# A change to a kernel

A Trainium2 kernel in raw Bass. Each change is traced through the code before it is run; then its result is given, and at the end why.

## The inputs

The reference program's inputs, by name, type and shape:

~~~text
x: float32 [4, 1024, 1024]
ctx_1024: float32 [4, 1024, 512]
L0_attn_w_qkv: float32 [1024, 3072]
L0_attn_w_out: float32 [1024, 1024]
L0_xattn_Wq: float32 [128, 512]
L0_xattn_bq: float32 [128]
L0_xattn_Wk: float32 [128, 512]
L0_xattn_bk: float32 [128]
L0_ffn_select_weight: float32 [8, 1024, 8]
L0_ffn_select_mean_diff: float32 [8, 1024]
L0_ffn_imp_center: float32 [8]
L0_ffn_imp_slope: float32 [8]
L0_ffn_lora_update: float32 [8, 1024, 8]
L0_ffn_lora_degen: float32 [8, 1024, 8]
L0_ffn_bias_w: float32 [8, 1024]
L0_ffn_debias_w: float32 [8, 1024]
~~~

## The kernel

This version passes the check below. Parts that the changes do not touch are left out, as marked.

~~~python
from contextlib import ExitStack
import concourse.bass as bass
from concourse import mybir
F32 = mybir.dt.float32
F32R = mybir.dt.float32r
BF16 = mybir.dt.bfloat16
F16 = mybir.dt.float16
I32 = mybir.dt.int32
ALU = mybir.AluOpType
ACT = mybir.ActivationFunctionType
AX_X = mybir.AxisListType.X
P = 128
BATCH, SEQ, DM = 4, 1024, 1024
HEADS, HD = 16, 64
PAIRS = HEADS // 2
TB = SEQ // P
KC = DM // P
CTX, CD = 512, 128
CC = CTX // P
CQ = SEQ // 4
EXPERTS, SEL, LOW = 8, 8, 8
FW = EXPERTS * SEL + EXPERTS * LOW + EXPERTS
GK = EXPERTS * LOW + EXPERTS
GR = GK + 1
HALF = 512
EPS = 1e-5
PARTS = 4
UP_X, UP_A = 2.0 ** 10, 2.0 ** 14
NORM = 2.0 ** -24
Q_OUT = 2.0 ** -17
O_OUT = 2.0 ** -14
MASKED = -2.0 ** 110
LEAST = 2.0 ** -40
PE_BODY = """
# ... lines 35 to 37 left out
DVE_BODY = """
# ... lines 39 to 41 left out
ACT_BODY = """
# ... lines 43 to 45 left out
POOL_BODY = """
    WH2+ H00 H01 H10 H11 H20 H21 H30 H31 H40 H41 H50 H51 WH0++ H60 H61 WH1++ H70 H71
"""
SP_BODY = """
    WD2+ T0 WS0+ T1 WS1+ T2 WS2+ T3 T4 WD0++ T5 T6 WD1++ T7 V+
"""
PE_TAIL = """
    S2 S3 M1- S4 G0 S5 G1 M0 S6 G2 B00 S7 G3 B01 B10 B11 M1 B20 N0 B21 N1 B30 N2 B31 N3 B40 N4 B41 N5 B50 N6 B51 N7
    B60 B61 B70 B71 Z00 Z01 Z10 Z11 Z20 Z21 Z30 F0 Z31 Z40 F1 D0 Z41 Z50 F2 D1 U0 Z51 Z60 F3 D2 U1 Z61 Z70 F4 D3 U2
    Z71 F5 D4 U3 P000+ P001+ P002+ P003+ P010+ P011+ P012+ P013+ F6 D5 U4 P100+ P101+ P102+ P103+ P110+ P111+
    P112+ P113+ F7 D6 U5 P200+ P201+ P202+ P203+ P210+ P211+ P212+ P213+ D7 U6 S0+ S1+ U7
"""
DVE_TAIL = """
    L70- L71- CL21 R0 X1 L00 L01 X2 R1 L10 L11 R2 X3 KL JL0 R3 OL1- X4 L20 L21 QL0 JL1 R4 L30 L31 X5 L40
    L41 QL1 JL2 R5 OL0 X6 L50 L51 R6 QL2 JL3 X7 L60 L61 R7 QL3 RA0 L70 L71 RA1 LB0 OL1 CX0 LL0 LB1 CR0 RA2 CX1 CLO0
    LB2 CR1 CX2 LL1 CLO1 CR2 RA3 CX3 CLO2 LB3 CR3 CX4 CLO3 CR4 RA4 CX5 CLO4 LB4 CR5 CX6 CLO5 CR6 RA5 CX7 CLO6 LB5
    CR7 CLO7 RA6 LB6 AB0+ AB1+ AL0+ RA7 LB7 AL1+
    AB2+ XB0 TB0 LL2 AL2+ AB3+ TL0 LL3 XB1 TB1 AL3+ AB4+ TL1 LL4 XB2 TB2 GA0 AL4+ AB5+ GB0 TL2 LL5 XB3 TB3 GA1
    WLO0 AL5+ AB6+ GB1 TL3 LL6 XB4 TB4 GA2 WLO1 Y0 AL6+ AB7+ GB2 TL4 LL7 XB5 TB5 GA3 WLO2 Y1 AL7+ GB3 TL5 XB6 TB6
    GA4 WLO3 Y2 GB4 TL6 XB7 TB7 GA5 WLO4 Y3 GB5 TL7 CL00+ CL01+ GA6 WLO5 Y4 GB6 CL10+ CL11+ GA7 WLO6 Y5 GB7 CL20+
    CL21+ WLO7 Y6 X0+ Y7
"""
ACT_TAIL = """
    E00 E01 CH21 E10 E11 E20 E21 KH JH0 E30 E31 OH1- QH0 JH1 E40 E41 E50 E51 QH1 JH2 OH0 E60 E61 QH2 JH3 E70 E71
    QH3 LX0 OH1 CE0 LX1 CE1 CE2 CE3 LX2 CE4 CE5 CE6 CE7 AX0+ AX1+ AX2+ TX0 LX3 AX3+ TX1
    LX4 AX4+ TX2 GE0 LX5 AX5+ TX3 GE1 WHI0 LX6 AX6+ TX4 GE2 WHI1 LX7 AX7+ TX5 GE3 WHI2 TX6 GE4 WHI3 TX7 GE5 WHI4
    CH00+ CH01+ GE6 WHI5 CH10+ CH11+ GE7 WHI6 CH20+ WHI7 CH21+
"""
POOL_TAIL = """
    H00 H01 H10 H11 H20 H21 H30 H31 H40 H41 H50 H51 H60 H61 H70 H71 LS0 LH0 CHI0 LS1 CHI1 LH1 LS2 CHI2 CHI3 LS3
    CHI4 CHI5 LS4 CHI6 LS5 CHI7 LS6 AS0+ AS1+ AH0+ LS7
    AH1+ AS2+ LH2 AH2+ TS0 AS3+ TH0 LH3 AH3+ TS1 AS4+ TH1 LH4 AH4+ TS2 AS5+ TH2 LH5 AH5+ TS3 AS6+ TH3 LH6
    AH6+ TS4 AS7+ TH4 LH7 AH7+ TS5 TH5 TS6 TH6 TS7 TH7
"""
SP_TAIL = """
    OI0 OI1 T0 T1 OI2 T2 OI3 JI2 T3 T4 JI3 T5 RI0 T6 RI1 T7 WD0+ WD1+ WD2+ RI2 RI3 CT0 LT0 CT1 RI4
    LT1 RI5 CT2 CT3 RI6 CT4 CT5 RI7 CT6 CT7 AI0+ AI1+ AI2+ AT0+ AT1+ AI3+ LT2 AT2+
    TT0 AI4+ LT3 AT3+ TT1 AI5+ LT4 AT4+ AI6+ TT2 LT5 AT5+ AI7+ TT3 LT6 YO0 AT6+ TT4 LT7 YO1 AT7+ TT5
    YO2 TT6 YO3 TT7 YO4 WD0++ YO5 WD1++ YO6 V+ YO7
"""
PE_START = """
    WC+ P000+ P001+ P002+ P003+ P100+ P101+ P102+ P103+ P200+ P201+ P202+ P203+ CS SC0 P010+ P011+ P012+ P013+
    P110+ P111+ P112+ P113+ WC++ P210+ P211+ P212+ P213+ S0+ S1+
"""
DVE_START = """
# ... lines 91 to 93 left out
ACT_START = """
    AX0+ AX1+ AX2+ WN0+ AX3+ WN1+ AX4+ WN2+ AX5+ AX6+ AX7+ CH00+ CH10+ CH20+ CH01+ WN0++ WN1++ CH11+ WN2++ CH21+ WI0+++ WI1+++
"""
POOL_START = """
    AS0+ AS1+ AH0+ AS2+ AH1+ AS3+ AH2+ AS4+ AH3+ WH0+ AS5+ AH4+ WH1+ AS6+ AH5+ WH2+ AS7+ AH6+ AH7+ CF WH0++ WH1++
"""
SP_START = """
# ... lines 101 to 103 left out
ONCE = {
# ... lines 105 to 128 left out
def steps(text):
    order = []
    for word in text.split():
        name = word.rstrip("+-")
        kind = name.rstrip("0123456789")
        order.append((kind, tuple(int(c) for c in name[len(kind):]), word.count("+") - word.count("-")))
    return order
def decoder_layer(nc, x, w_qkv, w_out, ctx_t, w_ctx, b_ctx, w_ffn, v_ffn, w_up, center, slope, out):
    es = ExitStack()
    with es:
        def sem(name):
            return es.enter_context(nc.semaphore(name))
        def sems(names):
            return [sem(n) for n in names.split()]
        def sb(stack, name, shape, dt=F32):
            return stack.enter_context(nc.sbuf_tensor(name, shape, dt))
# ... lines 145 to 156 left out
        neg_half, bias_c = sizes[:, 101:102], sizes[:, 102:104]
# ... lines 158 to 169 left out
        xt, wo = r1, r1
        o16 = r2[:, :].rearrange("p (t s k q) -> p t s k q", t=TB, s=2, k=KC)
        x1 = r2[:, :].bitcast(F32).rearrange("p (t d) -> p t d", t=TB)
        pt = r3[:, :]
# ... lines 174 to 183 left out
        vn = sb(es, "vn", [P, 2, 2, TB, P], F16)
# ... lines 185 to 189 left out
        pn = sb(es, "pn", [P, 2, 4 * SEQ], F16)
# ... lines 191 to 204 left out
        with ExitStack() as s2:
            wc_raw = sb(s2, "wc_raw", [P, 2, CC, CD])
            wc_hi = sb(s2, "wc_hi", [P, 2, CC, CD], F32R)
            wc_lo = sb(s2, "wc_lo", [P, 2, CC, CD], F32R)
        w16 = sb(es, "w16", [P, 3, 2, KC, P], F16)
        with ExitStack() as s3:
            qk_hi = sb(s3, "qk_hi", [P, 2, SEQ], F32R)
            qk_lo = sb(s3, "qk_lo", [P, 2, SEQ], F32R)
        with ExitStack() as s4:
            ffn_raw = sb(s4, "ffn_raw", [P, KC, FW])
            vec_raw = sb(s4, "vec_raw", [P, KC, 2 * EXPERTS])
            ffn_prod = sb(s4, "ffn_prod", [P, KC, FW])
            up_raw = sb(s4, "up_raw", [GK, DM])
            ones = sb(s4, "ones", [P, P])
        xn3 = sb(es, "xn3", [P, 2, DM])
        t3 = sb(es, "t3", [P, 2, 2, KC, P], F16)
        wo_raw = xn3[:, 0, :]
        wo16 = t3[:, :, :, :, :].rearrange("p i s k t -> p i s (k t)")
        wo_scan = [xn3[:, 0, :]] + [
            t3[:, i, :, :, :].rearrange("p s k t -> p (s k t)").bitcast(F32) for i in range(2)]
        w_pairs = nc.dram_tensor("w_pairs", (3 * PAIRS, P, 2 * KC * P), F16).ap()
        wo_pairs = nc.dram_tensor("wo_pairs", (P, 2, KC, DM), F16).ap()
        ps_s = es.enter_context(nc.psum_tensor("ps_s", [P, 2, DM], F32))
        ps_p = es.enter_context(nc.psum_tensor("ps_p", [P, 2, HALF], F32))
        ps_o = es.enter_context(nc.psum_tensor("ps_o", [P, 2, HALF], F32))
        set_in, set_cst, set_prod, set_mm, set_free, set_split, set_hi = sems(
            "set_in set_cst set_prod set_mm set_free set_split set_hi")
        scan_in = [sem(f"scan_in{s}") for s in range(3)]
        scan_ok, own_ok, own_turn, own_step, own_up, grp_part, grp_turn, grp_step, grp_ok, up_o_ok = sems(
            "scan_ok own_ok own_turn own_step own_up grp_part grp_turn grp_step grp_ok up_o_ok")
        w_in = [sem(f"w_in{s}") for s in range(3)]
        wo_in = sem("wo_in")
        wh_ok, w_ok, woh_ok, wo_ok, wo_ld = sems("wh_ok w_ok woh_ok wo_ok wo_ld")
        w_st = [sem(f"w_st{t}") for t in range(3)]
        w_ld = [sem(f"w_ld{t}") for t in range(3)]
        wo_st = [sem(f"wo_st{s}") for s in range(2)]
        part_ok, ch_ok, c_ok, v_in = sems("part_ok ch_ok c_ok v_in")
        s_ok, peak_ok, low_ok, e_ok, den_ok, r_ok, h_ok, l_ok = sems(
            "s_ok peak_ok low_ok e_ok den_ok r_ok h_ok l_ok")
        t_in = [sem(f"t_in{s}") for s in range(2)]
        m_ok, oh_ok, o_ok = sems("m_ok oh_ok o_ok")
# ... lines 246 to 258 left out
        f_mm, f_read, f_step, f_z, f_e, f_w, f_g, f_x, l_turn, lt_ok, ll_ok, u_mm, y_ok, y_out = sems(
            "f_mm f_read f_step f_z f_e f_w f_g f_x l_turn lt_ok ll_ok u_mm y_ok y_out")
# ... lines 261 to 266 left out
        OF_PAIR = set("WI WN WC WD WS WH WL P CH CL V S X E H L T R M OH OL".split())
        def walk(engine, attend, rest):
# ... lines 269 to 273 left out
            for n in range(BATCH * PAIRS):
                b, p = divmod(n, PAIRS)
                for kind, args, off in (tails if p == PAIRS - 1 else bodies)[engine]:
# ... lines 277 to 284 left out
                    if off == 0:
                        for once, which, back_by in steps(ONCE.get((engine, n, kind + "".join(map(str, args))), "")):
                            rest(once, which, b + back_by)
        def rows(j):
            return slice(HD * j, HD * j + HD)
        def half(h):
            return slice(h * HALF, (h + 1) * HALF)
        def block_of(t):
            return slice(t * P, (t + 1) * P)
        def scores(q):
            base = HALF * (q % 2) if q < PARTS else 0
            return slice(base, base + (q + 1) * P)
        def turn_of(n, t, h):
            return 6 * n + (3 * h + t if n == 0 else 2 * t + h)
        def proj_bank(n, t, h):
            return ps_s[:, 0, half(turn_of(n, t, h) % 2)] if n % PAIRS == 0 else ps_p[:, h, :]
        def raw(n, t):
            if n == 0 or n == 1 and t == 2:
                return first_raw[:, 3 if n else t, :]
            return w_raw[:, t, :] if t < 2 else xn3[:, 1, :]
        def x_in(T):
            return x1[:, T, :] if T < TB else c_probs[:, T % 2, :]
        def junk(n):
            return pt[:, 8 * SEQ:9 * SEQ].rearrange("p (t d) -> p t d", t=TB) if n < 2 else o16[:, :, 0, PAIRS - 1, :]
        def sum_of(n, t):
            c = 8 * t + n if n < 4 or t < 2 else 32 + n - 4
            return squares[:, c:c + 1]
        def scan_sum(e):
            c = 24 + e if e < 8 else 12 + e
            return squares[:, c:c + 1]
        def scale(n, t):
            return up_w[:, 3 * n + t:3 * n + t + 1]
        def sc(n):
            return back[:, n % PAIRS:n % PAIRS + 1]
        def ctx_bank(t):
            return ps_o[:, 1, t * CQ:(t + 1) * CQ]
        def out_bank(i):
            return ps_p[:, :, :].rearrange("p h d -> p (h d)") if i < 2 else ps_s[:, i % 2, :]
        def norm3(i):
            return xn3[:, i % 3, :] if i % 3 < 2 else w_raw[:, 1, :]
        def qk_part(n, t, s, cols):
            return qk16[n % 2][:, (2 * t + s) * SEQ + cols.start:(2 * t + s) * SEQ + cols.stop]
        def pn_part(q, j, s, width):
            at0 = (2 * j + s) * width
            return pn[:, q % 2, at0:at0 + width]
        def probs_part(q, j, width):
            return probs[q % 2][:, j * SEQ:j * SEQ + width]
        def room(q):
            g, i = divmod(q, PARTS)
            return (28 * i, 28) if g else (76 + 12 * i, 12)
        def turned(q):
            at0 = room(q)[0] * P
            return pt[:, at0:at0 + 4 * (q + 1) * P].rearrange("p (a q) -> p a q", q=P)
        def keys_of(g, j, s, kb):
            q, a = max(kb, PARTS * g), 2 * j + s
            at0, step = room(q)
            return bass.AP(pt.tensor, pt.offset + (at0 + a * (q + 1) + kb) * P,
                           [pt.ap[0], [(step + a) * P, PARTS * g + PARTS - q], [1, P]])
        def heads_out(g, s, p):
            return o16[:, PARTS * g:PARTS * g + PARTS, s, p, :]
        def heads_bank(g):
            return ps_o[:, g, :].rearrange("p (t q) -> p t q", q=P)
        with nc.Block() as block:
            @block.sync
            def _(sp):
                def attend(kind, a, n):
# ... lines 351 to 355 left out
                    elif kind == "WS":
                        t, = a
                        if n < PAIRS:
                            sp.wait_ge(w_ok, 3 * n + t + 1)
                            sp.dma_start(w_pairs[3 * n + t], w16[:, t, :, :, :].rearrange("p s c d -> p (s c d)")
                                         ).then_inc(w_st[t], 16)
# ... lines 362 to 370 left out
                            sp.wait_ge(part_ok, 6 * (n - 1) + 2 * t + 2)
                        sp.dma_start(w16[:, t, :, :, :].rearrange("p s c d -> p (s c d)"), w_pairs[3 * (n % PAIRS) + t]
                                     ).then_inc(w_ld[t], 16)
                    elif kind == "T":
                        q, = a
                        sp.wait_ge(l_ok, 2 * (TB * n + q) + 2)
                        if q >= PARTS + 2:
                            sp.wait_ge(m_ok, 2 * n + 1)
                        elif q < PARTS and n > 0:
                            sp.wait_ge(m_ok, 2 * n)
                            if n % PAIRS == 0:
                                sp.wait_ge(xm_ok, n)
                        sp.dma_start_transpose(turned(q), pn[:, q % 2, 0:4 * (q + 1) * P]).then_inc(t_in[q % 2], 16)
                    elif kind == "V":
                        sp.wait_ge(c_ok, 6 * n + 6)
                        if n >= 2:
                            sp.wait_ge(m_ok, 2 * n - 2)
                        sp.dma_start_transpose(vn[:, n % 2, :, :, :].rearrange("p s k d -> p (s k) d"),
                                               vt16[:, :, :].rearrange("p s d -> p (s d)")).then_inc(v_in, 16)
                def constants():
                    sp.dma_start(ffn_raw[:, :, :], w_ffn.rearrange("(k p) c -> p k c", p=P)).then_inc(set_in, 16)
                    sp.dma_start(vec_raw[:, :, :], v_ffn.rearrange("(k p) c -> p k c", p=P)).then_inc(set_in, 16)
                    sp.dma_start(up_raw[:, :], w_up).then_inc(set_in, 16)
                    sp.dma_start(center_b[:, :], center.broadcast_to([P, EXPERTS])).then_inc(set_in, 16)
                    sp.dma_start(slope_b[:, :], slope.broadcast_to([P, EXPERTS])).then_inc(set_in, 16)
                    sp.dma_start(bias_c[:, :], b_ctx).then_inc(set_in, 16)
                def rest(kind, a, b):
                    if kind == "SI":
# ... lines 399 to 408 left out
                    T = TB * b + i
# ... lines 410 to 423 left out
                    elif kind == "VI":
                        if i == 0:
                            sp.wait_ge(scan_ok, 12)
                        else:
                            sp.wait_ge(wo_ok, i)
                        sp.dma_start(wo_raw, w_out[i]).then_inc(wo_in, 16)
                    elif kind == "VS":
                        sp.wait_ge(wo_ok, i + 1)
                        sp.dma_start(wo_pairs[:, :, i, :], wo16[:, i % 2, :, :]).then_inc(wo_st[i % 2], 16)
                    elif kind == "OI":
                        sp.wait_ge(part_ok, 6 * PAIRS * (b + 1))
                        if b == 0:
                            for s in range(2):
                                sp.wait_ge(wo_st[s], 64)
                        sp.dma_start(wo[:, :, 2 * i:2 * i + 2, :].rearrange("p s k d -> p s (k d)"),
                                     wo_pairs[:, :, 2 * i:2 * i + 2, :].rearrange("p s k d -> p s (k d)")
                                     ).then_inc(wo_ld, 16)
                    elif kind == "KI":
                        sp.wait_ge(part_ok, 6 * PAIRS * (b + 1) - 4)
                        sp.dma_start(wc_raw[:, :, :, :], w_ctx).then_inc(k_in, 16)
                    elif kind == "JI":
                        if i >= 2:
                            sp.wait_ge(j_ok, 4 * b + i - 1)
                        elif b == 0:
                            sp.wait_ge(w_ok, 3 * PAIRS)
                        else:
                            sp.wait_ge(y_ok, TB * b)
                        sp.dma_start(ctx_raw[:, i % 2, :, :], ctx_t[b, :, :, i * CQ:(i + 1) * CQ]).then_inc(j_in[i % 2], 16)
                    elif kind == "RI":
                        if i >= 2:
# ... lines 454 to 457 left out
                    elif kind == "CT":
                        sp.wait_ge(n_lo, T + 1)
                        sp.wait_ge(m_ok, 2 * PAIRS * (b + 1))
                        sp.dma_start_transpose(at[:, :, :, :].rearrange("p s k q -> p (s k) q")[:, :, block_of(i)],
                                               cn[:, i % 2, :, :].rearrange("p s d -> p (s d)")
# ... lines 463 to 482 left out
            def _(pe):
                def three(ps, lhs, rhs, ks, start=True, stop=True):
                    for k in ks:
                        (lh, ll), (rh, rl) = lhs(k), rhs(k)
                        pe.matmul(ps, lh, rh, start=start and k == ks[0], stop=False)
                        pe.matmul(ps, lh, rl, start=False, stop=False)
                        mm = pe.matmul(ps, ll, rh, start=False, stop=stop and k == ks[-1])
                    return mm
                def attend(kind, a, n):
# ... lines 492 to 530 left out
                    elif kind == "S":
# ... lines 532 to 549 left out
                        for j in range(2):
                            mm = pe.matmul(ps_s[:, j, to.stop - P:to.stop], ident_bf[:, :], mask_bf[:, :],
                                           start=False, stop=True, skip_group_check=True)
                        mm.then_inc(s_ok, 1)
                    elif kind == "M":
                        g, = a
                        for s in range(2):
                            pe.wait_ge(t_in[s], 16 * (4 * n + 2 * g + 2))
                        pe.wait_ge(v_in, 16 * (n + 1))
                        if n > 0:
# ... lines 560 to 563 left out
                            pe.wait_ge(own_up, n + 3)
                        if n == 2 and g == 1:
                            pe.wait_ge(grp_ok, 2)
                        if p == PAIRS - 1 and g == 1:
                            pe.wait_ge(ql_ok, 8 * b + 8)
                        for kb in range(PARTS * g + PARTS):
                            c = max(kb - PARTS * g, 0) * P
                            for vs, s in ((0, 0), (0, 1), (1, 0)):
                                for j in range(2):
                                    mm = pe.matmul(ps_o[rows(j), g, c:HALF], vn[:, n % 2, vs, kb, rows(j)],
                                                   keys_of(g, j, s, kb), start=kb == 0 and vs == 0 and s == 0,
                                                   stop=kb == PARTS * g + PARTS - 1 and vs == 1)
                        mm.then_inc(m_ok, 1)
                def constants():
                    pe.wait_ge(set_prod, 1)
                    pe.wait_ge(set_cst, 1)
                    for k in range(KC):
                        mm = pe.matmul(ps_p[:, 0, 0:FW], ones[:, :], ffn_prod[:, k, :], start=k == 0, stop=k == KC - 1)
                    mm.then_inc(set_mm, 1)
                def rest(kind, a, b):
                    if kind == "SC":
# ... lines 585 to 590 left out
                        else:
                            pe.wait_ge(o_ok, 4)
                            pe.wait_ge(own_up, 4)
                            for t in range(2):
                                mm = pe.transpose(ps_o[:, 1, block_of(t)], part_max[:, 1 + t:2 + t].broadcast_to([P, P]),
                                                  ident[:, :])
                            mm.then_inc(grp_turn, 1)
                        return
                    if kind == "CS":
# ... lines 600 to 602 left out
                    T = TB * b + i
                    if kind == "G":
# ... lines 605 to 610 left out
                        for t in range(2):
                            three(ctx_bank(t), lambda c: (wc_hi[:, t, c, :], wc_lo[:, t, c, :]),
                                  lambda c: (ctx_hi[:, c, :], ctx_lo[:, c, :]), list(range(CC))).then_inc(g_mm, 1)
                    elif kind == "N":
                        if i == 0:
                            pe.wait_ge(ql_ok, 8 * b + 8)
                            pe.wait_ge(x1_ok, TB * b + 2)
                        else:
                            pe.wait_ge(ce_ok, T)
                        for t in range(2):
                            mm = three(ps_p[:, t, :], lambda c: (qk_hi[:, 0, block_of(i)], qk_lo[:, 0, block_of(i)]),
                                       lambda c: (qk_hi[:, 1, half(t)], qk_lo[:, 1, half(t)]), [0])
                        mm.then_inc(n_mm, 1)
                    elif kind == "B":
                        if h == 0:
                            if i == 0:
                                pe.wait_ge(o_ok, 2 * PAIRS * (b + 1) - 1)
                                pe.wait_ge(wo_ld, 64 * (b + 1))
                                pe.wait_ge(c_ok, 6 * PAIRS * (b + 1))
                            elif i == 1:
                                pe.wait_ge(x1_ok, T)
                            elif i < 4:
                                pe.wait_ge(e_ok, 2 * TB * PAIRS * (b + 1))
                            else:
                                pe.wait_ge(x1_ok, T - 1)
                            if i == PARTS:
                                pe.wait_ge(o_ok, 2 * PAIRS * (b + 1))
                        mm = three(out_bank(i)[:, half(h)], lambda c: (o16[:, i, 0, c, :], o16[:, i, 1, c, :]),
                                   lambda c: (wo[:, 0, c, half(h)], wo[:, 1, c, half(h)]), list(range(KC)))
                        if h == 1:
                            mm.then_inc(out_mm, 1)
                    elif kind == "Z":
                        if h == 0:
                            pe.wait_ge(t2_in, 16 * (T + 1))
                            if i == 0:
# ... lines 646 to 653 left out
                        if h == 1:
                            mm.then_inc(xm_ok, 1)
                    elif kind == "F":
                        pe.wait_ge(t3_in, 16 * (T + 1))
                        if T > 0:
                            pe.wait_ge(f_read, T)
                        three(ps_o[:, 0, 0:FW], lambda c: (t3[:, i % 2, 0, c, :], t3[:, i % 2, 1, c, :]),
                              lambda c: (ffn16[:, 0, c, :], ffn16[:, 1, c, :]), list(range(KC))).then_inc(f_mm, 1)
                    elif kind == "D":
                        pe.wait_ge(f_g, T + 1)
                        if T > 0:
                            pe.wait_ge(ll_ok, T)
                        pe.transpose(ps_o[0:GR, 1, 0:P], low_h[:, i % 2, :], ident[:, :]).then_inc(l_turn, 1)
                    elif kind == "U":
                        pe.wait_ge(ll_ok, T + 1)
                        if i == 0:
                            pe.wait_ge(ce_ok, TB * (b + 1))
                        else:
                            pe.wait_ge(y_ok, T)
                        for t in range(2):
                            mm = three(ps_p[:, t, :], lambda c: (lt_hi[:, :], lt_lo[:, :]),
# ... lines 675 to 678 left out
            def _(act):
# ... lines 680 to 730 left out
                def rest(kind, a, b):
# ... lines 732 to 740 left out
                    T = TB * b + i
# ... lines 742 to 754 left out
                            act.wait_ge(s_ok, TB * (PAIRS * (b + 1) - 1))
                        act.activation(ctx_hi[:, :, :], ctx_raw[:, i % 2, :, :], ACT.Copy).then_inc(jh_ok, 1)
                    elif kind == "QH":
                        act.wait_ge(g_mm, 8 * b + 2 * i + 2)
                        if b == 0 and i == 0:
                            act.wait_ge(wo_ok, KC)
                        for t in range(2):
                            act.activation(qk_hi[:, t, i * CQ:(i + 1) * CQ], ctx_bank(t), ACT.Identity,
                                           bias=bias_c[:, t:t + 1], scale=1.0).then_inc(qh_ok, 1)
                    elif kind == "CE":
                        act.wait_ge(n_low, T + 1)
                        if i < 2:
                            act.wait_ge(s_ok, TB * PAIRS * (b + 1))
                        else:
# ... lines 769 to 771 left out
                    elif kind == "LX":
# ... lines 773 to 775 left out
                        else:
                            for s in range(2):
                                act.wait_ge(t_in[s], 16 * 4 * PAIRS * (b + 1))
                        act.activation(xn2, x1[:, i, :], ACT.Identity, bias=sh2[:, i:i + 1],
                                       scale=rs2[:, i:i + 1]).then_inc(b_xn, 1)
# ... lines 781 to 791 left out
                    elif kind == "WHI":
                        act.wait_ge(l_turn, T + 1)
                        if T > 0:
                            act.wait_ge(u_mm, T)
                        act.activation(lt_hi[:, :], ps_o[0:GR, 1, 0:P], ACT.Copy).then_inc(lt_ok, 1)
                walk("ACT", attend, rest)
            @block.vector
            def _(dve):
                def pair_rest(to, bank, scale, rounded, ok):
                    dve.scalar_tensor_tensor(out=to, in0=bank, scalar=scale, in1=rounded, op0=ALU.mult,
                                             op1=ALU.subtract).then_inc(ok, 1)
                def stats(src, bn, mv, T, ok_bn, ok_mv):
                    for h in range(2):
                        ins = dve.bn_stats(bn[:, T % 2, h, :], src[:, half(h)])
                    ins.then_inc(ok_bn, 1)
                    dve.wait_ge(ok_bn, T + 1)
                    dve.bn_aggr(mv, bn[:, T % 2, :, :].rearrange("p h c -> p (h c)")).then_inc(ok_mv, 1)
# ... lines 809 to 863 left out
                    def then(ins, i):
                        ins.then_inc(step, 1)
                        dve.wait_ge(step, count + i)
# ... lines 867 to 877 left out
                def own_scales(n):
                    c = 3 * n
                    dve.wait_ge(own_turn, n + 1)
                    powers(slice(c, c + 3), (ps_o[:, 1, 0:3 * P], True), own_step, 4 * n)
                    dve.tensor_scalar(up_w[:, c:c + 3], inverse[:, :], 2.0 ** 13, None, ALU.mult)
                    dve.tensor_scalar(sc(n), power[:, c:c + 1], power[:, c + 1:c + 2], 2.0 ** -15, ALU.mult,
                                      ALU.mult)
                    dve.drain().then_inc(own_up, 1)
                    dve.wait_ge(own_up, n + 1)
                def out_sizes():
                    dve.wait_ge(own_ok, 12)
                    dve.wait_ge(scan_ok, 12)
                    dve.tensor_reduce(part_max[:, 1:3], squares[:, 16:32].rearrange("p (g i) -> p g i", i=8), AX_X,
                                      ALU.max).then_inc(grp_part, 1)
                def out_scales():
                    dve.wait_ge(grp_turn, 2)
                    powers(slice(25, 27), (ps_o[:, 1, 0:2 * P], True), grp_step, 4)
                    dve.tensor_copy(up_w[:, 25:26], inverse[:, 0:1])
                    dve.tensor_scalar(up_w[:, 26:27], inverse[:, 1:2], 2.0 ** 13, None, ALU.mult)
                    dve.tensor_scalar(c_out, power[:, 25:26], power[:, 26:27], 2.0 ** -19, ALU.mult, ALU.mult)
                    dve.drain().then_inc(grp_ok, 1)
                    dve.wait_ge(grp_ok, 2)
                def ffn_scale():
                    c = slice(24, 25)
                    dve.wait_ge(grp_turn, 1)
                    powers(c, (ps_p[:, 0, 0:P], False), grp_step, 0)
                    dve.tensor_scalar(up_w[:, c], inverse[:, 0:1], 2.0 ** 13, None, ALU.mult)
                    dve.tensor_scalar(c_ffn, power[:, c], 2.0 ** -23, None, ALU.mult)
                    dve.tensor_scalar(c_ffn2, power[:, c], -2.0 ** -22, None, ALU.mult)
                    dve.drain().then_inc(grp_ok, 1)
                    dve.wait_ge(grp_ok, 1)
                def constants():
                    dve.wait_ge(set_in, 96)
                    for lo_c, hi_c, src in ((0, 64, 0), (64, 128, EXPERTS)):
                        dve.tensor_tensor(
                            ffn_prod[:, :, lo_c:hi_c].rearrange("p k (n s) -> p k n s", s=SEL),
                            ffn_raw[:, :, lo_c:hi_c].rearrange("p k (n s) -> p k n s", s=SEL),
                            vec_raw[:, :, src:src + EXPERTS].unsqueeze(3).broadcast_to([P, KC, EXPERTS, SEL]), ALU.mult)
                    dve.tensor_tensor(ffn_prod[:, :, 128:FW], ffn_raw[:, :, 128:FW], vec_raw[:, :, 0:EXPERTS],
                                      ALU.mult).then_inc(set_prod, 1)
                    dve.tensor_reduce(part_max[:, 0:1], ffn_raw[:, :, :].rearrange("p k c -> p (k c)"), AX_X, ALU.max,
                                      apply_absolute_value=True).then_inc(grp_part, 1)
                    dve.memset(up_hi[EXPERTS * LOW:GR, :].bitcast(F32), 1.0)
                    dve.memset(up_lo[EXPERTS * LOW:GR, :].bitcast(F32), 0.0).then_inc(set_split, 1)
                    dve.wait_ge(set_split, 1)
                    dve.tensor_copy(up_hi[0:GK, :], up_raw[:, :]).then_inc(set_split, 1)
                    dve.wait_ge(set_split, 2)
                    dve.tensor_tensor(up_lo[0:GK, :], up_raw[:, :], up_hi[0:GK, :].bitcast(F32), ALU.subtract)
                    dve.wait_ge(set_mm, 1)
                    dve.tensor_copy(ffn_c[:, :], ps_p[:, 0, 0:FW]).then_inc(set_free, 1)
                def ffn_rest():
                    dve.wait_ge(set_hi, 1)
                    dve.scalar_tensor_tensor(out=ffn16[:, 1, :, :], in0=ffn_raw[:, :, :], scalar=up_w[:, 24:25],
                                             in1=ffn16[:, 0, :, :], op0=ALU.mult, op1=ALU.subtract)
                STEPS = 13
                def gate_step(ins, T, count):
                    ins.then_inc(f_step, 1)
                    dve.wait_ge(f_step, T * STEPS + count)
# ... lines 936 to 972 left out
                def rest(kind, a, b):
                    i, = a if a else (0,)
                    T = TB * b + i
# ... lines 976 to 1000 left out
                    elif kind == "VL":
                        dve.wait_ge(woh_ok, i + 1)
                        pair_rest(wo16[:, i % 2, 1, :], wo_raw, up_o[:, i:i + 1], wo16[:, i % 2, 0, :], wo_ok)
                    elif kind == "KL":
# ... lines 1005 to 1012 left out
                    elif kind == "QL":
                        if b == 0 and i == 0:
                            for s in range(2):
                                dve.wait_ge(wo_st[s], 64)
                        dve.wait_ge(qh_ok, 8 * b + 2 * i + 2)
                        for t in range(2):
                            r = slice(i * CQ, (i + 1) * CQ)
                            dve.scalar_tensor_tensor(out=qk_lo[:, t, r], in0=ctx_bank(t), scalar=bias_c[:, t:t + 1],
                                                     in1=qk_hi[:, t, r].bitcast(F32), op0=ALU.add,
                                                     op1=ALU.subtract).then_inc(ql_ok, 1)
                    elif kind == "CX":
                        c = slice(i, i + 1)
                        dve.wait_ge(n_mm, T + 1)
                        dve.tensor_reduce(c_peak[:, c], ps_p[:, :, :].rearrange("p h d -> p (h d)"), AX_X,
                                          ALU.max).then_inc(n_peak, 1)
                        dve.wait_ge(n_peak, T + 1)
                        dve.tensor_scalar(c_low[:, c], c_peak[:, c], -1.0, None, ALU.mult).then_inc(n_low, 1)
# ... lines 1030 to 1038 left out
                    elif kind == "RA":
                        dve.wait_ge(out_mm, T + 1)
                        dve.wait_ge(xr_in[i % 2], 16 * (T // 2 + 1))
                        dve.scalar_tensor_tensor(out=x1[:, i, :], in0=out_bank(i), scalar=c_out, in1=x_res[:, i % 2, :],
                                                 op0=ALU.mult, op1=ALU.add).then_inc(x1_ok, 1)
                    elif kind == "LB":
                        dve.wait_ge(x1_ok, T + 1)
# ... lines 1046 to 1049 left out
                    elif kind == "XB":
                        dve.wait_ge(xm_ok, T + 1)
                        dve.scalar_tensor_tensor(out=x1[:, i, :], in0=ps_s[:, i % 2, :], scalar=1.0 / (UP_X * UP_A),
                                                 in1=x1[:, i, :], op0=ALU.mult, op1=ALU.add).then_inc(x2_ok, 1)
                    elif kind == "TB":
                        dve.wait_ge(x2_ok, T + 1)
# ... lines 1056 to 1075 left out
            def _(pool):
                def rounded(to, src, scale, ok):
                    pool.tensor_scalar(to, src, scale, 1.0, ALU.mult, ALU.mult).then_inc(ok, 1)
                def sigma(T, mv, ve, rs, sh, ok_mv, ok_ve, ok_rs, ok_sh):
                    pool.wait_ge(ok_mv, T + 1)
                    pool.tensor_scalar(ve, mv[:, 1:2], EPS, UP_X ** -2, ALU.add, ALU.mult).then_inc(ok_ve, 1)
                    pool.wait_ge(ok_ve, T + 1)
                    pool.tensor_tensor(rs, ve, neg_half[:, :], ALU.pow).then_inc(ok_rs, 1)
                    pool.wait_ge(ok_rs, T + 1)
                    pool.tensor_scalar(sh, mv[:, 0:1], rs, -1.0, ALU.mult, ALU.mult).then_inc(ok_sh, 1)
# ... lines 1086 to 1106 left out
                def rest(kind, a, b):
# ... lines 1108 to 1113 left out
                    T = TB * b + i
# ... lines 1115 to 1167 left out
def kernel(x, ctx_1024, L0_attn_w_qkv, L0_attn_w_out, L0_xattn_Wq, L0_xattn_bq, L0_xattn_Wk, L0_xattn_bk,
# ... lines 1169 to 1173 left out
    def by_columns(w, n):
        return np.asarray(w).transpose(1, 0, 2).reshape(DM, n)
# ... lines 1176 to 1193 left out
    args = [nc.dram_tensor(f"in_{n}", a.shape, mybir.dt.from_np(a.dtype), kind="ExternalInput").ap()
            for n, a in arrays.items()]
    out = nc.dram_tensor("out", (BATCH, TB, P, DM), F32, kind="ExternalOutput").ap()
# ... lines 1197 to 1200 left out
~~~

## The check

Each version is built for the chip and then run in the instruction-level simulator with its race detector on. The run must end, and the outputs must be finite and agree with the reference within bounds. A version can fail by a data race, a semaphore race, a deadlock, NaN or inf, wrong values, a read of memory that it has not written, or a refusal by the build. The simulator fills memory that was never written with NaN and refuses most reads of bytes that still belong to an earlier tile. The race detector takes semaphore waits and drains, with what follows from them, as order. Queue order serves between TensorE's matmuls and transposes, except in the row-tile case below; on another engine it does not order a compute instruction's write after an earlier compute instruction's read, whatever the distance. It also counts as data races, when nothing orders them, two engines on one PSUM bank and 32-partition quadrant, reads included; two matmuls from different row tiles of one tiling mode into one bank and quadrant; and two Pool instructions in which different Q7 cores both read or both write the same 16 partitions, the cores being counted from each operand's start partition. A wait on an engine's compute instruction covers its earlier compute instructions. Most reads of SBUF or PSUM bytes last written under another tensor's name are refused, padding included.

## Change 1, to the kernel above

~~~diff
--- before.py
+++ after.py
@@ -56,7 +56,7 @@
     P112+ P113+ F7 D6 U5 P200+ P201+ P202+ P203+ P210+ P211+ P212+ P213+ D7 U6 S0+ S1+ U7
 """
 DVE_TAIL = """
-    L70- L71- CL21 R0 X1 L00 L01 X2 R1 L10 L11 R2 X3 KL JL0 R3 OL1- X4 L20 L21 QL0 JL1 R4 L30 L31 X5 L40
+    L70- L71- CL21 R0 X1 L00 L01 X2 R1 X3 L10 L11 R2 L20 L21 R3 KL JL0 OL1- X4 L30 L31 R4 QL0 JL1 X5 L40
     L41 QL1 JL2 R5 OL0 X6 L50 L51 R6 QL2 JL3 X7 L60 L61 R7 QL3 RA0 L70 L71 RA1 LB0 OL1 CX0 LL0 LB1 CR0 RA2 CX1 CLO0
     LB2 CR1 CX2 LL1 CLO1 CR2 RA3 CX3 CLO2 LB3 CR3 CX4 CLO3 CR4 RA4 CX5 CLO4 LB4 CR5 CX6 CLO5 CR6 RA5 CX7 CLO6 LB5
     CR7 CLO7 RA6 LB6 AB0+ AB1+ AL0+ RA7 LB7 AL1+
@@ -66,7 +66,7 @@
     CL21+ WLO7 Y6 X0+ Y7
 """
 ACT_TAIL = """
-    E00 E01 CH21 E10 E11 E20 E21 KH JH0 E30 E31 OH1- QH0 JH1 E40 E41 E50 E51 QH1 JH2 OH0 E60 E61 QH2 JH3 E70 E71
+    E00 E01 CH21 E10 E11 E20 E21 KH JH0 E30 E31 OH1- E40 E41 QH0 JH1 E50 E51 QH1 JH2 OH0 E60 E61 QH2 JH3 E70 E71
     QH3 LX0 OH1 CE0 LX1 CE1 CE2 CE3 LX2 CE4 CE5 CE6 CE7 AX0+ AX1+ AX2+ TX0 LX3 AX3+ TX1
     LX4 AX4+ TX2 GE0 LX5 AX5+ TX3 GE1 WHI0 LX6 AX6+ TX4 GE2 WHI1 LX7 AX7+ TX5 GE3 WHI2 TX6 GE4 WHI3 TX7 GE5 WHI4
     CH00+ CH01+ GE6 WHI5 CH10+ CH11+ GE7 WHI6 CH20+ WHI7 CH21+
@@ -78,7 +78,7 @@
     AH6+ TS4 AS7+ TH4 LH7 AH7+ TS5 TH5 TS6 TH6 TS7 TH7
 """
 SP_TAIL = """
-    OI0 OI1 T0 T1 OI2 T2 OI3 JI2 T3 T4 JI3 T5 RI0 T6 RI1 T7 WD0+ WD1+ WD2+ RI2 RI3 CT0 LT0 CT1 RI4
+    T0 T1 OI0 T2 T3 OI1 JI2 T4 OI2 JI3 OI3 T5 RI0 T6 RI1 T7 WD0+ WD1+ WD2+ RI2 RI3 CT0 LT0 CT1 RI4
     LT1 RI5 CT2 CT3 RI6 CT4 CT5 RI7 CT6 CT7 AI0+ AI1+ AI2+ AT0+ AT1+ AI3+ LT2 AT2+
     TT0 AI4+ LT3 AT3+ TT1 AI5+ LT4 AT4+ AI6+ TT2 LT5 AT5+ AI7+ TT3 LT6 YO0 AT6+ TT4 LT7 YO1 AT7+ TT5
     YO2 TT6 YO3 TT7 YO4 WD0++ YO5 WD1++ YO6 V+ YO7
@@ -208,16 +208,16 @@
             wc_lo = sb(s2, "wc_lo", [P, 2, CC, CD], F32R)
         w16 = sb(es, "w16", [P, 3, 2, KC, P], F16)
         with ExitStack() as s3:
-            qk_hi = sb(s3, "qk_hi", [P, 2, SEQ], F32R)
-            qk_lo = sb(s3, "qk_lo", [P, 2, SEQ], F32R)
+            qk_pair = sb(s3, "qk_pair", [P, 4, 2, 2, CQ], F32R)
         with ExitStack() as s4:
             ffn_raw = sb(s4, "ffn_raw", [P, KC, FW])
             vec_raw = sb(s4, "vec_raw", [P, KC, 2 * EXPERTS])
             ffn_prod = sb(s4, "ffn_prod", [P, KC, FW])
             up_raw = sb(s4, "up_raw", [GK, DM])
             ones = sb(s4, "ones", [P, P])
-        xn3 = sb(es, "xn3", [P, 2, DM])
-        t3 = sb(es, "t3", [P, 2, 2, KC, P], F16)
+        late = sb(es, "late", [P, 4 * 2 * KC * P], F16)
+        xn3 = late[:, 0:2 * 2 * DM].bitcast(F32).rearrange("p (s d) -> p s d", s=2)
+        t3 = late[:, 2 * 2 * DM:4 * 2 * KC * P].rearrange("p (i s k t) -> p i s k t", i=2, s=2, k=KC)
         wo_raw = xn3[:, 0, :]
         wo16 = t3[:, :, :, :, :].rearrange("p i s k t -> p i s (k t)")
         wo_scan = [xn3[:, 0, :]] + [
@@ -234,7 +234,8 @@
             "scan_ok own_ok own_turn own_step own_up grp_part grp_turn grp_step grp_ok up_o_ok")
         w_in = [sem(f"w_in{s}") for s in range(3)]
         wo_in = sem("wo_in")
-        wh_ok, w_ok, woh_ok, wo_ok, wo_ld = sems("wh_ok w_ok woh_ok wo_ok wo_ld")
+        wh_ok, w_ok, woh_ok, wo_ok = sems("wh_ok w_ok woh_ok wo_ok")
+        wo_ld = [sem(f"wo_ld{i}") for i in range(PARTS)]
         w_st = [sem(f"w_st{t}") for t in range(3)]
         w_ld = [sem(f"w_ld{t}") for t in range(3)]
         wo_st = [sem(f"wo_st{s}") for s in range(2)]
@@ -318,6 +319,12 @@
             return back[:, n % PAIRS:n % PAIRS + 1]
         def ctx_bank(t):
             return ps_o[:, 1, t * CQ:(t + 1) * CQ]
+        def qk_quarter(i, s, t):
+            return qk_pair[:, i, s, t, :]
+        def q_block(i, s):
+            return qk_pair[:, i // 2, s, 0, i % 2 * P:i % 2 * P + P]
+        def k_half(h, s):
+            return qk_pair[:, 2 * h:2 * h + 2, s, 1, :]
         def out_bank(i):
             return ps_p[:, :, :].rearrange("p h d -> p (h d)") if i < 2 else ps_s[:, i % 2, :]
         def norm3(i):
@@ -329,17 +336,26 @@
             return pn[:, q % 2, at0:at0 + width]
         def probs_part(q, j, width):
             return probs[q % 2][:, j * SEQ:j * SEQ + width]
-        def room(q):
+        def room(p, q):
             g, i = divmod(q, PARTS)
-            return (28 * i, 28) if g else (76 + 12 * i, 12)
-        def turned(q):
-            at0 = room(q)[0] * P
-            return pt[:, at0:at0 + 4 * (q + 1) * P].rearrange("p (a q) -> p a q", q=P)
-        def keys_of(g, j, s, kb):
-            q, a = max(kb, PARTS * g), 2 * j + s
-            at0, step = room(q)
-            return bass.AP(pt.tensor, pt.offset + (at0 + a * (q + 1) + kb) * P,
-                           [pt.ap[0], [(step + a) * P, PARTS * g + PARTS - q], [1, P]])
+            if g:
+                return pt, 28 * i, 28
+            if p == PAIRS - 1:
+                return late[:, :], 12 * i + 4 if i else 56, 12
+            return pt, 76 + 12 * i, 12
+        def turned(p, q):
+            where, at0, _ = room(p, q)
+            return where[:, at0 * P:(at0 + 4 * (q + 1)) * P].rearrange("p (a q) -> p a q", q=P)
+        def runs_of(p, g, kb):
+            q = max(kb, PARTS * g)
+            if p == PAIRS - 1 and q == 0:
+                return [(0, 1), (1, PARTS - 1)]
+            return [(q, PARTS * g + PARTS - q)]
+        def keys_of(p, j, s, kb, q, count):
+            a = 2 * j + s
+            where, at0, step = room(p, q)
+            return bass.AP(where.tensor, where.offset + (at0 + a * (q + 1) + kb) * P,
+                           [where.ap[0], [(step + a) * P, count], [1, P]])
         def heads_out(g, s, p):
             return o16[:, PARTS * g:PARTS * g + PARTS, s, p, :]
         def heads_bank(g):
@@ -374,13 +390,21 @@
                     elif kind == "T":
                         q, = a
                         sp.wait_ge(l_ok, 2 * (TB * n + q) + 2)
-                        if q >= PARTS + 2:
+                        if n % PAIRS == PAIRS - 1 and q < PARTS:
+                            if n < PAIRS:
+                                for s in range(2):
+                                    sp.wait_ge(wo_st[s], 64)
+                            else:
+                                sp.wait_ge(y_ok, TB * (n // PAIRS))
+                        elif n % PAIRS == PAIRS - 1:
+                            sp.wait_ge(m_ok, 2 * n)
+                        elif q >= PARTS + 2:
                             sp.wait_ge(m_ok, 2 * n + 1)
                         elif q < PARTS and n > 0:
                             sp.wait_ge(m_ok, 2 * n)
                             if n % PAIRS == 0:
                                 sp.wait_ge(xm_ok, n)
-                        sp.dma_start_transpose(turned(q), pn[:, q % 2, 0:4 * (q + 1) * P]).then_inc(t_in[q % 2], 16)
+                        sp.dma_start_transpose(turned(n % PAIRS, q), pn[:, q % 2, 0:4 * (q + 1) * P]).then_inc(t_in[q % 2], 16)
                     elif kind == "V":
                         sp.wait_ge(c_ok, 6 * n + 6)
                         if n >= 2:
@@ -437,7 +461,7 @@
                                 sp.wait_ge(wo_st[s], 64)
                         sp.dma_start(wo[:, :, 2 * i:2 * i + 2, :].rearrange("p s k d -> p s (k d)"),
                                      wo_pairs[:, :, 2 * i:2 * i + 2, :].rearrange("p s k d -> p s (k d)")
-                                     ).then_inc(wo_ld, 16)
+                                     ).then_inc(wo_ld[i], 16)
                     elif kind == "KI":
                         sp.wait_ge(part_ok, 6 * PAIRS * (b + 1) - 4)
                         sp.dma_start(wc_raw[:, :, :, :], w_ctx).then_inc(k_in, 16)
@@ -567,12 +591,13 @@
                         if p == PAIRS - 1 and g == 1:
                             pe.wait_ge(ql_ok, 8 * b + 8)
                         for kb in range(PARTS * g + PARTS):
-                            c = max(kb - PARTS * g, 0) * P
-                            for vs, s in ((0, 0), (0, 1), (1, 0)):
-                                for j in range(2):
-                                    mm = pe.matmul(ps_o[rows(j), g, c:HALF], vn[:, n % 2, vs, kb, rows(j)],
-                                                   keys_of(g, j, s, kb), start=kb == 0 and vs == 0 and s == 0,
-                                                   stop=kb == PARTS * g + PARTS - 1 and vs == 1)
+                            for q, count in runs_of(p, g, kb):
+                                c = q % PARTS * P
+                                for vs, s in ((0, 0), (0, 1), (1, 0)):
+                                    for j in range(2):
+                                        mm = pe.matmul(ps_o[rows(j), g, c:c + count * P], vn[:, n % 2, vs, kb, rows(j)],
+                                                       keys_of(p, j, s, kb, q, count), start=kb == 0 and vs == s == 0 and q % PARTS == 0,
+                                                       stop=kb == PARTS * g + PARTS - 1 and vs == 1)
                         mm.then_inc(m_ok, 1)
                 def constants():
                     pe.wait_ge(set_prod, 1)
@@ -618,14 +643,13 @@
                         else:
                             pe.wait_ge(ce_ok, T)
                         for t in range(2):
-                            mm = three(ps_p[:, t, :], lambda c: (qk_hi[:, 0, block_of(i)], qk_lo[:, 0, block_of(i)]),
-                                       lambda c: (qk_hi[:, 1, half(t)], qk_lo[:, 1, half(t)]), [0])
+                            mm = three(ps_p[:, t, :], lambda c: (q_block(i, 0), q_block(i, 1)),
+                                       lambda c: (k_half(t, 0), k_half(t, 1)), [0])
                         mm.then_inc(n_mm, 1)
                     elif kind == "B":
                         if h == 0:
                             if i == 0:
                                 pe.wait_ge(o_ok, 2 * PAIRS * (b + 1) - 1)
-                                pe.wait_ge(wo_ld, 64 * (b + 1))
                                 pe.wait_ge(c_ok, 6 * PAIRS * (b + 1))
                             elif i == 1:
                                 pe.wait_ge(x1_ok, T)
@@ -635,8 +659,12 @@
                                 pe.wait_ge(x1_ok, T - 1)
                             if i == PARTS:
                                 pe.wait_ge(o_ok, 2 * PAIRS * (b + 1))
-                        mm = three(out_bank(i)[:, half(h)], lambda c: (o16[:, i, 0, c, :], o16[:, i, 1, c, :]),
-                                   lambda c: (wo[:, 0, c, half(h)], wo[:, 1, c, half(h)]), list(range(KC)))
+                        for g in range(PARTS):
+                            if (i, h) == (0, 0):
+                                pe.wait_ge(wo_ld[g], 16 * (b + 1))
+                            mm = three(out_bank(i)[:, half(h)], lambda c: (o16[:, i, 0, c, :], o16[:, i, 1, c, :]),
+                                       lambda c: (wo[:, 0, c, half(h)], wo[:, 1, c, half(h)]), [2 * g, 2 * g + 1],
+                                       g == 0, g == PARTS - 1)
                         if h == 1:
                             mm.then_inc(out_mm, 1)
                     elif kind == "Z":
@@ -758,8 +786,10 @@
                         act.wait_ge(g_mm, 8 * b + 2 * i + 2)
                         if b == 0 and i == 0:
                             act.wait_ge(wo_ok, KC)
+                        if i == 1:
+                            act.wait_ge(m_ok, 2 * PAIRS * (b + 1) - 1)
                         for t in range(2):
-                            act.activation(qk_hi[:, t, i * CQ:(i + 1) * CQ], ctx_bank(t), ACT.Identity,
+                            act.activation(qk_quarter(i, 0, t), ctx_bank(t), ACT.Identity,
                                            bias=bias_c[:, t:t + 1], scale=1.0).then_inc(qh_ok, 1)
                     elif kind == "CE":
                         act.wait_ge(n_low, T + 1)
@@ -1016,9 +1046,8 @@
                                 dve.wait_ge(wo_st[s], 64)
                         dve.wait_ge(qh_ok, 8 * b + 2 * i + 2)
                         for t in range(2):
-                            r = slice(i * CQ, (i + 1) * CQ)
-                            dve.scalar_tensor_tensor(out=qk_lo[:, t, r], in0=ctx_bank(t), scalar=bias_c[:, t:t + 1],
-                                                     in1=qk_hi[:, t, r].bitcast(F32), op0=ALU.add,
+                            dve.scalar_tensor_tensor(out=qk_quarter(i, 1, t), in0=ctx_bank(t), scalar=bias_c[:, t:t + 1],
+                                                     in1=qk_quarter(i, 0, t).bitcast(F32), op0=ALU.add,
                                                      op1=ALU.subtract).then_inc(ql_ok, 1)
                     elif kind == "CX":
                         c = slice(i, i + 1)
~~~

### Trace

1. The hunks in order.
- DVE_TAIL: X3 moves ahead of L10; L20, L21 and R3 move ahead of KL and JL0; L30, L31 and R4 move ahead of QL0.
- ACT_TAIL: E40 E41 move ahead of QH0 JH1.
- SP_TAIL: the OI loads spread between T0..T5.
- Allocation: `qk_hi`/`qk_lo` become `qk_pair`; `xn3`/`t3` become views of `late`.
- `wo_ld` becomes four semaphores.
- Accessors: `qk_quarter`, `q_block`, `k_half`, `room`, `turned`, `runs_of`, `keys_of`.
- Waits change in T; OI, M, N, B, QH and QL are adapted.

2. Bytes. `late` is 4*2*8*128 = 8192 F16, or 16384 bytes. `xn3` takes elements 0..4095, 2048 in F32, which is 2 x 1024. `t3` takes 4096..8191, and 2*2*8*128 = 4096 fits. The old pair was 8192 + 8192 bytes, so the total is the same. `qk_pair` is 4*2*2*256*4 = 16384, as before. The s4 tensors need 4352+512+4352+4096+512 = 13824 bytes, under 16384. Space is unchanged.

3. Overlap map in 256-byte blocks of `late`. Quarter i of `qk_pair` is blocks 16i..16i+15. For p = 7, `room` gives q=0 blocks 56..59, q=1 16..23, q=2 28..39, q=3 40..55. They are disjoint and leave 0..15 free. Quarter 0 is exactly 0..15, so QH0 and QL0 may write while T0..T3 land. QH1 writes blocks 16..23, with QL1 on 24..31. Its line is `act.wait_ge(m_ok, 2 * PAIRS * (b + 1) - 1)`: at b=0 this is 15, and M0 of n=7 brings m_ok to 2*7+1 = 15. QL1 follows through `qh_ok`. Quarters 2 and 3 come later on the same engines.

4. Key addresses. For the run (1,3), the AP starts at 16 + 2a + kb and steps 12 + a. At q=2 it should be 28 + 3a + kb, which equals 16+2a+kb+12+a. At q=3, 40 + 4a + kb agrees. q=0 has its own run with count 1. For kb=1, q=1 and count 3 give c=128, width 384. For kb=3, count 1 covers 384:512. For g=1, kb=0 gives q=4, c=0, count 4, as before.

5. Does the split of kb=0 break accumulation? The start flag stands on columns 0:128 for each j at vs=s=0. The run on 128:512 has start False. The Trainium skill (PSUM) says the first matmul clears bits of the whole 2 KiB bank over the quadrants written, and a matmul without it overwrites where bits are clear. j=0 takes partitions 0..63 and j=1 64..127, and each start precedes any other write in its quadrants. Columns 128:512 are overwritten at the first product, then added to. Could a group check object? The earlier version closed a group opened at 0:512 with a stop on 384:512 only, so a stop on exactly the opened columns is not what it demands. No printed line shows a refusal.

6. T0..T3 of n=7 drop `m_ok`. Who used those bytes? `wo16` is t3: the new wait is `wo_st[s]` 64 for both s, four stores each of 16, so all eight stores have read it. `raw(7,2)` is `xn3[:, 1, :]`, blocks 16..31, overwritten by T1 and T2. Its last readers are WH2/WL2 of n=7. SP passed V of n=7 (`V+` in the n=6 body), which waits c_ok 48; those parts come from the t=2 projection on `w16`, hence after the raw reads. That orders it. The partly left out attend and ONCE give the inner links.

7. For b=1, n=15: the wait is y_ok 8. Y7 of batch 0 follows U7, D7 and F7, so t3 and xn3 reads are over, and N reads of `qk_pair` are older still. Raw loads are not used for n>=8.

8. T4..T7 of the last pair wait m_ok 2n, that is M1 of the previous pair. They write pt blocks 0..19, 28..51, 56..83, 84..115. M0 of this pair reads `late`, so the dropped 2n+1 wait for q>=6 guards nothing in pt. The next pair n=8 waits m_ok 16 and xm_ok as before.

9. Could t_in become ambiguous, now that T0 may finish before `M1-` waits for 16*4n = 112? T0 waits l_ok, whose pn slot needs T6 of n=6 complete, so 112 is reached beforehand. In every ordinary pair T4 already runs unordered with M0's wait on t_in[0]. The pn guard itself lies in left-out lines, but it must stand apart from T's m_ok wait, since pn is filled before that wait.

10. Names. Bytes from the transposes are written and read as `late`; Q and K are written and read as `qk_pair`; later xn3 and t3 are written again as `late` before being read. No read crosses names.

11. N operands: `q_block(5,s)` is quarter 2, offset 128, i.e. column 640 = 5*128. `k_half(1,s)` is quarters 2 and 3, t=1: 2 x 256 = 512 columns. The matmul already takes a three-dimensional moving AP against a flat output in M. Legal and right.

12. B: the k chunks are [0,1],[2,3],[4,5],[6,7], start only at g=0 and stop only at g=3. `start and k == ks[0]` gives one start. wo_ld[g] waits 16(b+1), with one DMA per batch per semaphore. Later blocks of B follow in PE order, so the loads are covered.

13. Deadlock search. QH1 needs M0; M0 needs T0..T3 and PE past G1; G1 needs JL1, and JH1 is after QH0, after E41, after X4. X4 precedes QL0 on DVE, and S4 precedes G0 on PE. L31 comes before QL0, so T3 can go. R4 needs E41, which now precedes QH0. Closed without a ring.
B00 needs OI3, behind T4, JI3 and OI2. T4 needs L41, before QL1 on DVE; JI3 needs j_ok 4b+2, from JL1. Neither needs B00 or G3. JL2 needs JI2, ahead of T4, and G1. No ring.

14. R3 now precedes KL on DVE, while E30 follows KH and JH0 on ACT. Does JH0 wait on KL? Its visible wait is `s_ok`; the rest is left out, and JH0 has no data from KL. X3 early needs S3, which needs E1, whose inputs lie earlier. E20 needs L0 and E30 needs L1, both earlier in DVE order.

15. PSUM: M0 writes ps_o bank 0 while QH/QL read bank 1; G1 waits on QL0 in the left-out guard of G, unaffected. SP remains the only transpose stream printed.

16. Weighing. The riskiest new access is T1/T2 of the last pair into `late` against raw(7,2) and then QH1. It is closed by V's `c_ok` wait, the `wo_st` waits and the new `m_ok` wait in QH. Residual risk lies in the split start flag and in left-out waits around KH/JH0. No fault was found; the forecast is a pass.

Verdict before the run: it passes the check (chance of passing: 80 in 100).

### Result

The version passed the check.

## Why change 1 passed

A near version failed with a semaphore race:

~~~text
SemaphoreRace: PE (I-4502) waits for semaphore $128 wo_ld >= 48, which can be met by SP (I-399) (incremented it to 48) and also by SP (I-405) (incremented it to 64): on hardware the wait may pass after either.
~~~

From that version to this one:

~~~diff
--- before.py
+++ after.py
@@ -235,5 +235,6 @@
         w_in = [sem(f"w_in{s}") for s in range(3)]
         wo_in = sem("wo_in")
-        wh_ok, w_ok, woh_ok, wo_ok, wo_ld = sems("wh_ok w_ok woh_ok wo_ok wo_ld")
+        wh_ok, w_ok, woh_ok, wo_ok = sems("wh_ok w_ok woh_ok wo_ok")
+        wo_ld = [sem(f"wo_ld{i}") for i in range(PARTS)]
         w_st = [sem(f"w_st{t}") for t in range(3)]
         w_ld = [sem(f"w_ld{t}") for t in range(3)]
@@ -461,5 +462,5 @@
                         sp.dma_start(wo[:, :, 2 * i:2 * i + 2, :].rearrange("p s k d -> p s (k d)"),
                                      wo_pairs[:, :, 2 * i:2 * i + 2, :].rearrange("p s k d -> p s (k d)")
-                                     ).then_inc(wo_ld, 16)
+                                     ).then_inc(wo_ld[i], 16)
                     elif kind == "KI":
                         sp.wait_ge(part_ok, 6 * PAIRS * (b + 1) - 4)
@@ -661,5 +662,5 @@
                         for g in range(PARTS):
                             if (i, h) == (0, 0):
-                                pe.wait_ge(wo_ld, 64 * b + 16 * (g + 1))
+                                pe.wait_ge(wo_ld[g], 16 * (b + 1))
                             mm = three(out_bank(i)[:, half(h)], lambda c: (o16[:, i, 0, c, :], o16[:, i, 1, c, :]),
                                        lambda c: (wo[:, 0, c, half(h)], wo[:, 1, c, half(h)]), [2 * g, 2 * g + 1],
~~~

Each OI load now raises its own semaphore, `.then_inc(wo_ld[i], 16)`, and block B takes `pe.wait_ge(wo_ld[g], 16 * (b + 1))` before chunks 2g and 2g+1. Only load g of batch b can bring `wo_ld[g]` to that value. The load of batch b + 1 waits `part_ok` at `6 * PAIRS * (b + 2)`, projections that PE issues after the B blocks of batch b, so it cannot meet the earlier wait.

The near version kept one `wo_ld` and waited `64 * b + 16 * (g + 1)`. At b = 0 and g = 2 that is 48, the value in the message: SP (I-399) raises it to 48 and SP (I-405) to 64, with nothing making I-405 wait for that PE wait or for the completion of I-399's load. The message reflects the checker's rule: a wait is refused when different unordered increments can meet it, as here, where the increment which the wait did not count is ordered neither after the wait nor after the increments that it counted. The Trainium skill's DMA page gives the chip's reason: up to 16 engines finish independently, so a later load's early increments can fill an earlier load's count while its data is still landing. It asks for one semaphore per in-flight slot.

The passing kernel before the change also shared `wo_ld`, but its only wait was `64 * (b + 1)`, the full count of all four loads. With the four loads left unordered, splitting that wait on the one semaphore left the wait for 48 open to two loads; the four semaphores remove this. The near version on a chip: not run.

The trace in hindsight. The forecast was right. Step 12 decided it: one load per batch on each semaphore, waited at 16(b+1), and later B blocks behind it in PE order; it did not say what sharing would have cost. Step 9 is false where it says "16*4n = 112": for n = 7 that is 448, which is also what M1 of pair 6 waits for, 16 * (24 + 2 + 2). The doubt in step 5 about the split start flag is settled for the build and the simulator. Step 9's pn guard, step 14's S3, E20 and KH/JH0 dependencies and step 15's guard of G1 rested on left-out lines.

To carry over. When one wait for a whole batch of DMAs is split into waits for each load, check that each later load on the same semaphore is ordered after the wait or after the completion of the loads that the wait counts; otherwise wait for the full count or give each load its own semaphore.
